# A change to a kernel

A Trainium2 kernel in Tile for eight cores. Each change is traced through the code before it is run; then its result is given, and at the end why.

## The reference

~~~python
import numpy as np
import jax
import jax.numpy as jnp
def _softmax(x, axis=-1):
    return jax.nn.softmax(x, axis=axis)
def _gelu(x):
    return jax.nn.gelu(x, approximate=True)
def _silu(x):
    return jax.nn.silu(x)
def _sigmoid(x):
    return jax.nn.sigmoid(x)
def _layernorm(x, axis=-1, eps=1e-05):
    m = jnp.mean(x, axis=axis, keepdims=True)
    v = jnp.var(x, axis=axis, keepdims=True)
    return (x - m) / jnp.sqrt(v + eps)
def _scatter_add(tgt, idx, src, axis=0):
    return tgt.at[idx].add(src)
def _segment_sum(src, seg, n):
    return jax.ops.segment_sum(src, seg, n)
kernel_name = 'mk_flamingo_gated_d1_seqx_r4_2f8323'
def setup_float32(seed: int=0):
    np.random.seed(seed)
    _w = jnp.asarray
    def _rec_inputs():
        import jax
        import jax.numpy as jnp
        _rk = jax.random.key(0)
        x = -7.109e-05 + 0.9999 * jax.random.normal(jax.random.fold_in(_rk, 1), (16, 128, 1024), jnp.float32)
        _lenS = 128 - jax.random.randint(jax.random.fold_in(_rk, 7), (16,), 0, max(1, 128 // 4) + 1, jnp.int32)
        _lenS2 = 128 - jax.random.randint(jax.random.fold_in(_rk, 8), (16,), 0, max(1, 128 // 4) + 1, jnp.int32)
        _ctx_4096P = jax.random.normal(jax.random.fold_in(_rk, 11), (16, 16, 1024), jnp.float32)
        _ctx_4096c = jax.random.dirichlet(jax.random.fold_in(_rk, 511), 0.3 * jnp.ones((16,), jnp.float32), (16, 128))
        _ctx_4096t = jnp.einsum('bsk,bkd->bsd', _ctx_4096c, _ctx_4096P)
        _ctx_4096t = _ctx_4096t * jax.lax.rsqrt(jnp.mean(jnp.square(_ctx_4096t)) + 1e-12) * 0.953939
        ctx_4096 = -2.6191e-05 + 0.999952 * (_ctx_4096t + 0.3 * jax.random.normal(jax.random.fold_in(_rk, 611), (16, 128, 1024), jnp.float32))
        _g = jax.random.normal(jax.random.fold_in(_rk, 9001), (2, 1), jnp.float32)
        _g = jnp.sign(_g) * jnp.maximum(jnp.abs(_g), 1.0) + (_g == 0) * 1.0
        g_xattn = _g[0]
        g_ffn = _g[1]
        return (x, ctx_4096, g_xattn, g_ffn)
    x, ctx_4096, g_xattn, g_ffn = _rec_inputs()
    def _L0_xattn_setup():
        import jax, jax.numpy as jnp
        import numpy as np
        TEXT_DIM = 1024
        FEATURE_DIM = 1024
        def _xavier_uniform(key, shape):
            fan_in, fan_out = (shape[1], shape[0])
            limit = float(np.sqrt(6.0 / (fan_in + fan_out)))
            return jax.random.uniform(key, shape, jnp.float32, -limit, limit)
        key = jax.random.key(0)
        k1, k2, k3, k4 = jax.random.split(key, 4)
        text = jax.random.normal(k1, (8, 512, TEXT_DIM), jnp.float32)
        features = jax.random.normal(k2, (8, 144, FEATURE_DIM), jnp.float32)
        Wq = _xavier_uniform(k3, (FEATURE_DIM, TEXT_DIM))
        bq = jnp.zeros((FEATURE_DIM,), jnp.float32)
        Wk = _xavier_uniform(k4, (FEATURE_DIM, FEATURE_DIM))
        bk = jnp.zeros((FEATURE_DIM,), jnp.float32)
        return {'text': text, 'features': features, 'Wq': Wq, 'bq': bq, 'Wk': Wk, 'bk': bk}
    _L0_xattn_all = _L0_xattn_setup()
    _L0_xattn_in = {k: v for k, v in _L0_xattn_all.items() if k in ('Wq', 'bq', 'Wk', 'bk')}
    del _L0_xattn_all
    def _L0_ffn_setup():
        import jax, jax.numpy as jnp
        import numpy as np
        IN_F = 1024
        OUT_F = 1024
        RANK = 8
        NUM_EXPERTS = 64
        TOP_K = 16
        ROUTER_DIM = 16
        ALPHA = 32
        SCALING = ALPHA / TOP_K
        BOTTLENECK = NUM_EXPERTS * RANK
        key = jax.random.key(0)
        ks = jax.random.split(key, 5)
        x = jax.random.normal(ks[0], (4, 1024, IN_F), dtype=jnp.float32)
        bound_a = float(np.sqrt(6.0 / IN_F))
        A_w = jax.random.uniform(ks[1], (BOTTLENECK, IN_F), jnp.float32, -bound_a, bound_a)
        B_w = jax.random.normal(ks[2], (OUT_F, BOTTLENECK), dtype=jnp.float32) * 0.02
        Wq_w = jax.random.normal(ks[3], (ROUTER_DIM, IN_F), dtype=jnp.float32) * 0.02
        keys = jax.random.normal(ks[4], (NUM_EXPERTS, ROUTER_DIM), dtype=jnp.float32) * 0.01
        return {'x': x, 'A_w': A_w, 'B_w': B_w, 'Wq_w': Wq_w, 'keys': keys}
    _L0_ffn_all = _L0_ffn_setup()
    _L0_ffn_in = {k: v for k, v in _L0_ffn_all.items() if k in ('A_w', 'B_w', 'Wq_w', 'keys')}
    del _L0_ffn_all
    return {'x': x, 'ctx_4096': ctx_4096, 'g_xattn': g_xattn, 'g_ffn': g_ffn, 'L0_xattn_Wq': _L0_xattn_in['Wq'], 'L0_xattn_bq': _L0_xattn_in['bq'], 'L0_xattn_Wk': _L0_xattn_in['Wk'], 'L0_xattn_bk': _L0_xattn_in['bk'], 'L0_ffn_A_w': _L0_ffn_in['A_w'], 'L0_ffn_B_w': _L0_ffn_in['B_w'], 'L0_ffn_Wq_w': _L0_ffn_in['Wq_w'], 'L0_ffn_keys': _L0_ffn_in['keys']}
def reference_float32(x, ctx_4096, g_xattn, g_ffn, L0_xattn_Wq, L0_xattn_bq, L0_xattn_Wk, L0_xattn_bk, L0_ffn_A_w, L0_ffn_B_w, L0_ffn_Wq_w, L0_ffn_keys):
    import jax
    import jax.numpy as jnp
    def _L0_xattn_ref(text, features, Wq, bq, Wk, bk):
        import jax, jax.numpy as jnp
        import numpy as np
        TEXT_DIM = 1024
        FEATURE_DIM = 1024
        def _xavier_uniform(key, shape):
            fan_in, fan_out = (shape[1], shape[0])
            limit = float(np.sqrt(6.0 / (fan_in + fan_out)))
            return jax.random.uniform(key, shape, jnp.float32, -limit, limit)
        Q = jnp.einsum('btx,dx->btd', text, Wq) + bq
        K = jnp.einsum('bpx,dx->bpd', features, Wk) + bk
        scale = 1.0 / jnp.sqrt(jnp.asarray(K.shape[-1], K.dtype))
        scores = jnp.einsum('btd,bpd->btp', Q, K) * scale
        attn = jax.nn.softmax(scores, axis=-1)
        attended = jnp.einsum('btp,bpd->btd', attn, features)
        return attended
    def _L0_ffn_ref(x, A_w, B_w, Wq_w, keys):
        import jax, jax.numpy as jnp
        import numpy as np
        IN_F = 1024
        OUT_F = 1024
        RANK = 8
        NUM_EXPERTS = 64
        TOP_K = 16
        ROUTER_DIM = 16
        ALPHA = 32
        SCALING = ALPHA / TOP_K
        BOTTLENECK = NUM_EXPERTS * RANK
        q = jnp.einsum('bsd,rd->bsr', x, Wq_w)
        scores = jnp.einsum('bsr,er->bse', q, keys)
        top_vals, top_idx = jax.lax.top_k(scores, TOP_K)
        top_w = jax.nn.softmax(top_vals, axis=-1)
        gate = jnp.sum(jax.nn.one_hot(top_idx, NUM_EXPERTS, dtype=top_w.dtype) * top_w[..., None], axis=-2)
        z = jnp.einsum('bsd,nd->bsn', x, A_w)
        z = z.reshape(*z.shape[:-1], NUM_EXPERTS, RANK)
        z_gated = (z * gate[..., None]).reshape(*z.shape[:-2], BOTTLENECK)
        out = jnp.einsum('bsn,on->bso', z_gated, B_w) * SCALING
        return out
    x = x + jnp.tanh(g_xattn[0]) * _L0_xattn_ref(_layernorm(x, axis=-1), ctx_4096, L0_xattn_Wq, L0_xattn_bq, L0_xattn_Wk, L0_xattn_bk)
    x = x + jnp.tanh(g_ffn[0]) * _L0_ffn_ref(_layernorm(x, axis=-1), L0_ffn_A_w, L0_ffn_B_w, L0_ffn_Wq_w, L0_ffn_keys)
    return x
_drawn_inputs = setup_float32
def setup_float32(seed=0):
    import zlib
    import numpy as np
    out = dict(_drawn_inputs(seed))
    spreads = {'L0_xattn_bq': (0.0, 0.52), 'L0_xattn_bk': (0.0, 0.8)}
    factors = {}
    for name, (base, spread) in spreads.items():
        noise = np.random.default_rng([zlib.crc32(name.encode()), seed]).standard_normal(out[name].shape)
        drawn = base * np.exp(spread * noise) if base else spread * noise
        out[name] = jnp.asarray(drawn.astype(out[name].dtype))
    for name, factor in factors.items():
        out[name] = (out[name] * factor).astype(out[name].dtype)
    return out
def setup_inputs():
    return {k: jnp.asarray(v).astype(jnp.bfloat16) for k, v in setup_float32(0).items()}
def reference(**inputs):
    out = reference_float32(**{k: v.astype(jnp.float32) for k, v in inputs.items()})
    return jax.tree.map(lambda v: v.astype(jnp.bfloat16), out)
~~~

## The kernel

This version passes the check below.

~~~python
import concourse.bass as bass
from concourse import mybir
from concourse.libnrt import (
    PhysicalAddress,
    get_dma_mask_from_physical,
    logical_to_physical_core_id,
)
from concourse.masks import make_identity
BF = mybir.dt.bfloat16
F32 = mybir.dt.float32
AF = mybir.ActivationFunctionType
OP = mybir.AluOpType
AX = mybir.AxisListType
EPS = 1e-5
NEG = -3.0e38
ALL8 = ("core_a", "core_b", "hbm")
def input_shard_spec():
    return {
        "x": (ALL8, None, None),
        "ctx_4096": (ALL8, None, None),
        "L0_xattn_Wq": (None, ("core_a", "core_b")),
        "L0_xattn_Wk": (None, "hbm"),
        "L0_ffn_A_w": (ALL8, None),
        "L0_ffn_B_w": (ALL8, None),
    }
def _to_rank0(arm):
    rank = arm.logical % 8
    me = int(arm) % 128
    dst = logical_to_physical_core_id(arm.logical - rank, arm.node_id_4, trn_type="TRN2")
    pa = PhysicalAddress.from_phys(dst)
    return rank, pa, get_dma_mask_from_physical(me, dst)
def kernel(tc, ins, outs):
    nc = tc.nc
    x, ctx = ins["x"], ins["ctx_4096"]
    Wq, Wk = ins["L0_xattn_Wq"], ins["L0_xattn_Wk"]
    bq = ins["L0_xattn_bq"]
    A, B = ins["L0_ffn_A_w"], ins["L0_ffn_B_w"]
    Wr, keys = ins["L0_ffn_Wq_w"], ins["L0_ffn_keys"]
    gx, gf = ins["g_xattn"], ins["g_ffn"]
    out = outs[0]
    GROUPS = [list(range(8))]
    PIECES = ((0, 0, 512), (0, 512, 512), (1, 0, 256), (1, 512, 512), (1, 256, 256))
    HEAD = ((1, 2, 1), (2, 5, 2), (5, 7, 1), (3, 4, 1), (7, 8, 1))
    PART = ((1, 3, 1), (4, 7, 1), (3, 8, 4))
    TAIL = ((1, 2, 1), (2, 5, 2), (5, 7, 1), (3, 8, 4))
    RUNS = [[range(*g) for g in gs] for gs in (HEAD, HEAD, PART, TAIL, PART)]
    with (
        tc.sbuf_pool(name="main", bufs=1) as sb,
        tc.sbuf_pool(name="work", bufs=2) as wk,
        tc.psum_pool(name="ps", bufs=1) as ps,
        tc.psum_pool(name="acc", bufs=1) as pacc,
    ):
        m_cols = (128, 128, 256)
        mall = [sb.tile([128, 8, 2 * n + n // 128], BF, name=f"mall{j}") for j, n in enumerate(m_cols)]
        wall_a = sb.tile([128, 8, 512], BF, name="wall_a")
        wall_b = sb.tile([128, 8, 512], BF, name="wall_b")
        gat = [
            [sb.tile([128, len(g), PIECES[p][2]], BF, name=f"gat{p}_{g[0]}") for g in RUNS[p]] for p in range(5)
        ]
        wq_sb = sb.tile([128, 8, 256], BF, name="wq_sb")
        wk_sb = [sb.tile([128, 8, 256], BF, name=f"wk_sb{c}") for c in range(2)]
        bq_sb = sb.tile([128, 8], BF, name="bq_sb")
        xs = [sb.tile([128, 1024], BF, name=f"xs{b}") for b in range(2)]
        cs = [sb.tile([128, 1024], BF, name=f"cs{b}") for b in range(2)]
        a_sb = sb.tile([64, 1024], BF, name="a_sb")
        b_sb = sb.tile([128, 512], BF, name="b_sb")
        wr_sb = sb.tile([16, 1024], BF, name="wr_sb")
        key_sb = sb.tile([128, 128], BF, name="key_sb")
        g_sb = sb.tile([128, 2], BF, name="g_sb")
        ac = sb.tile([128, 1024], BF, name="ac")
        wrc = sb.tile([128, 1024], BF, name="wrc")
        warm = sb.tile([128, 512], BF, name="warm")
        for t in (warm, key_sb, ac, wrc):
            nc.vector.memset(t[:], 0.0)
        wq_v = Wq.rearrange("(p k) c -> p k c", k=8)
        wk_v = Wk.rearrange("(p k) c -> p k c", k=8)
        k_lo, k_hi = slice(0, 4), slice(4, 8)
        nc.sync.dma_start(wk_sb[0][:, k_lo, :], wk_v[:, k_lo, 0:256])
        nc.scalar.dma_start(wq_sb[:, k_lo, :], wq_v[:, k_lo, :])
        nc.sync.dma_start(wk_sb[0][:, k_hi, :], wk_v[:, k_hi, 0:256])
        nc.scalar.dma_start(wq_sb[:, k_hi, :], wq_v[:, k_hi, :])
        nc.scalar.dma_start(bq_sb[:], bq.rearrange("(p k) -> p k", k=8))
        nc.sync.dma_start(xs[0][:], x[0])
        nc.sync.dma_start(wk_sb[1][:, k_lo, :], wk_v[:, k_lo, 256:512])
        nc.sync.dma_start(wk_sb[1][:, k_hi, :], wk_v[:, k_hi, 256:512])
        nc.sync.dma_start(xs[1][:], x[1])
        nc.scalar.preload_act_table_set("natural_log_exp_and_others")
        nc.sync.dma_start(wr_sb[:], Wr[:, :])
        nc.sync.dma_start(key_sb[0:64, 0:16], keys[:, :])
        nc.sync.dma_start(g_sb[:, 0:1], gx[:].partition_broadcast(128))
        nc.sync.dma_start(g_sb[:, 1:2], gf[:].partition_broadcast(128))
        eps_t = sb.tile([128, 1], F32, name="eps_t")
        nc.vector.memset(eps_t[:], EPS)
        ident = sb.tile([128, 128], BF, name="ident")
        make_identity(nc, ident[:])
        turn, held = [0], set()
        def next_bank():
            while True:
                turn[0] = (turn[0] + 1) % 4
                if turn[0] not in held:
                    return f"bank{turn[0]}"
        x2p = [[pacc.tile([128, 512], F32, name=f"x2_{b}{h}") for h in range(2)] for b in range(2)]
        with tc.collective(
            replica_groups=GROUPS,
            shared_outs=[t[:] for t in (*mall, wall_a, wall_b, *(t for g in gat for t in g))],
            sems=5 + sum(len(runs) for runs in RUNS),
        ) as cc:
            s_m, s_wa, s_wb = cc.sems[0:3], cc.sems[3], cc.sems[4]
            s_g, at = [], 5
            for runs in RUNS:
                s_g.append(cc.sems[at : at + len(runs)])
                at += len(runs)
            def clear_banks():
                for i in range(7):
                    b, h = divmod(i % 4, 2)
                    nc.tensor.matmul(x2p[b][h][:], warm[:, 0:128], warm[:], start=True, stop=True)
            def keep_warm(n):
                pw = ps.tile([128, 512], F32, name="pw", tag=next_bank())
                for _ in range(n):
                    nc.tensor.matmul(pw[:], warm[:, 0:128], warm[:], start=True, stop=True)
            def m_acc(c, i):
                return x2p[0][0][:, i * 256 : (i + 1) * 256] if c == 0 else x2p[1][i][:, 0:256]
            def m_mm(c, k0, k1):
                for k in range(k0, k1):
                    for i in range(2):
                        nc.tensor.matmul(
                            m_acc(c, i), wq_sb[:, k, i * 128 : (i + 1) * 128], wk_sb[c][:, k, :],
                            start=False, stop=(k == 7), skip_group_check=True,
                        )
            def m_send(j, between=()):
                c, n = (0, 128) if j < 2 else (1, 256)
                c0 = 128 * j if j < 2 else 0
                mine = sb.tile([128, 2 * n + n // 128], BF, name=f"mine{j}")
                if c == 0:
                    nc.scalar.copy(
                        mine[:, 0:256].rearrange("p (i n) -> p i n", i=2),
                        x2p[0][0][:].rearrange("p (i n) -> p i n", i=2)[:, :, c0 : c0 + 128],
                    )
                else:
                    for i in range(2):
                        nc.scalar.copy(mine[:, i * 256 : (i + 1) * 256], m_acc(c, i))
                for f in between:
                    f()
                pu = ps.tile([128, 2], F32, name=f"pu{j}", tag=next_bank())
                for y in range(n // 128):
                    for k in range(8):
                        nc.tensor.matmul(
                            pu[:, y : y + 1], wk_sb[c][:, k, c0 + y * 128 : c0 + (y + 1) * 128], bq_sb[:, k : k + 1],
                            start=(k == 0), stop=(k == 7),
                        )
                nc.scalar.mul(mine[:, 2 * n : 2 * n + n // 128], pu[:, 0 : n // 128], 1.0 / 32)
                inc = cc.remote_dma_broadcast_einops(mall[j][:], mine[:], remote_sem=s_m[j], repeat="R p f -> S p R f")
                cc.wait_inc(s_m[j], inc, acquire=[mall[j][:]])
            xnT = sb.tile([128, 8, 2, 128], BF, name="xnT")
            rstd1 = [sb.tile([128, 1], F32, name=f"rstd1_{b}") for b in range(2)]
            h1 = [sb.tile([128, 1], F32, name=f"hl_{b}") for b in range(2)]
            st1 = [sb.tile([128, 2, 6], F32, name=f"st{b}") for b in range(2)]
            mv1 = [sb.tile([128, 2], F32, name=f"mv{b}") for b in range(2)]
            xn = [sb.tile([128, 1024], BF, name=f"xn{b}") for b in range(2)]
            def ln1_stats(b, h):
                nc.vector.bn_stats(st1[b][:, h, :], xs[b][:, h * 512 : (h + 1) * 512])
            def ln1_rstd(b):
                nc.vector.bn_aggr(mv1[b][:], st1[b][:].rearrange("p a b -> p (a b)"))
                ln = wk.tile([128, 1], F32, name="ln")
                nc.scalar.activation(ln[:], mv1[b][:, 1:2], AF.Ln, bias=eps_t[:])
                nc.scalar.activation(rstd1[b][:], ln[:], AF.Exp, scale=-0.5)
                nc.scalar.mul(h1[b][:], ln[:], 0.5)
            def ln1_xn(b):
                nc.vector.tensor_scalar(xn[b][:], xs[b][:], mv1[b][:, 0:1], rstd1[b][:], OP.subtract, OP.mult)
            def xn_trans(b):
                px = [ps.tile([128, 4, 128], BF, name=f"px{j}", tag=next_bank()) for j in range(2)]
                for k in range(8):
                    nc.tensor.transpose(px[k // 4][:, k % 4, :], xn[b][:, k * 128 : (k + 1) * 128], ident[:])
                nc.vector.tensor_copy(xnT[:, 0:4, b, :], px[0][:])
                (nc.vector.tensor_copy if b else nc.scalar.copy)(xnT[:, 4:8, b, :], px[1][:])
            wm_a = sb.tile([128, 512], BF, name="wm_a")
            wm_b = sb.tile([128, 512], BF, name="wm_b")
            asum = sb.tile([64, 1], F32, name="asum")
            def a_sum():
                nc.scalar.activation(ac[0:64, :], a_sb[:], AF.Identity, accum_out=asum[:])
            def a_center():
                nc.vector.tensor_scalar(asum[:], asum[:], 1.0 / 1024, None, OP.mult)
                nc.vector.tensor_scalar(ac[0:64, :], a_sb[:], asum[:], None, OP.subtract)
            def a_share():
                pa = ps.tile([128, 8, 64], F32, name="pa", tag=next_bank())
                for k in range(8):
                    nc.tensor.matmul(pa[:, k, :], ac[:, k * 128 : (k + 1) * 128], ident[:, 0:64], start=True, stop=True)
                nc.vector.tensor_copy(wm_a[:], pa[:].rearrange("p k n -> p (k n)"))
                inc = cc.remote_dma_broadcast_einops(wall_a[:], wm_a[:], remote_sem=s_wa, repeat="R p f -> S p R f")
                cc.wait_inc(s_wa, inc, acquire=[wall_a[:]])
            def b_share():
                pb = ps.tile([128, 4, 128], BF, name="pb", tag=next_bank())
                for k in range(4):
                    nc.tensor.transpose(pb[:, k, :], b_sb[:, k * 128 : (k + 1) * 128], ident[:])
                nc.scalar.mul(wm_b[:], pb[:].rearrange("p k n -> p (k n)"), tg[:, 1:2])
            def b_send():
                inc = cc.remote_dma_broadcast_einops(wall_b[:], wm_b[:], remote_sem=s_wb, repeat="R p f -> S p R f")
                cc.wait_inc(s_wb, inc, acquire=[wall_b[:]])
            gT = sb.tile([128, 8, 256], BF, name="gT")
            uf = [sb.tile([128, 2, n // 128], F32, name=f"uf{j}") for j, n in enumerate(m_cols)]
            flip = [0]
            T = [dict(), dict()]
            def g_tile(h, yy, b, act=None, bank=None, k0=0, k1=8):
                j, y2 = (yy, 0) if yy < 2 else (2, yy - 2)
                fresh = bank is not None
                if fresh:
                    c0 = 256 + h * 128
                    pg = x2p[1][bank][:, c0 : c0 + 128]
                elif k0:
                    pg = T[b]["pg", h, yy]
                else:
                    pg = ps.tile([128, 128], F32, name="pg", tag=next_bank())[:]
                T[b]["pg", h, yy] = pg
                for k in range(k0, k1):
                    ab, i = divmod(k, 2)
                    c0 = i * m_cols[j] + y2 * 128
                    nc.tensor.matmul(
                        pg, mall[j][:, ab * 2 + h, c0 : c0 + 128], xnT[:, k, b, :],
                        start=(k == 0 and not fresh), stop=(k == 7), skip_group_check=fresh,
                    )
                if k1 < 8:
                    return
                dst = gT[:, h * 4 + yy, b * 128 : (b + 1) * 128]
                flip[0] ^= 1
                if act is not None:
                    flip[0] = act
                if flip[0]:
                    nc.scalar.activation(dst, pg, AF.Identity, bias=uf[j][:, h, y2 : y2 + 1], scale=1.0 / 32)
                else:
                    nc.vector.tensor_scalar(dst, pg, 1.0 / 32, uf[j][:, h, y2 : y2 + 1], OP.mult, OP.add)
            cT = sb.tile([128, 8, 2, 128], BF, name="cT")
            def c_trans(b, j):
                pc = ps.tile([128, 4, 128], BF, name=f"pc{j}", tag=next_bank())
                for k in range(4):
                    c0 = (4 * j + k) * 128
                    nc.tensor.transpose(pc[:, k, :], cs[b][:, c0 : c0 + 128], ident[:])
                T[b]["pc"] = pc
                if not (b and j):
                    c_evac(b, j)
            def c_evac(b, j):
                (nc.scalar.copy if j else nc.vector.tensor_copy)(cT[:, 4 * j : 4 * j + 4, b, :], T[b]["pc"][:])
            tg = sb.tile([128, 2], F32, name="tg")
            tgr = [sb.tile([128, 1], F32, name=f"tgr{b}") for b in range(2)]
            def gates():
                neg1 = sb.tile([128, 2], F32, name="neg1")
                nc.gpsimd.memset(neg1[:], -1.0)
                nc.gpsimd.tensor_scalar(tg[:], g_sb[:], 40.0, None, OP.min)
                nc.scalar.activation(tg[:], tg[:], AF.Exp, scale=2.0)
                nc.gpsimd.tensor_scalar(tg[:], tg[:], 1.0, None, OP.add)
                nc.gpsimd.tensor_tensor(tg[:], tg[:], neg1[:], OP.pow)
                nc.gpsimd.tensor_scalar(tg[:], tg[:], -2.0, 1.0, OP.mult, OP.add)
                for b in range(2):
                    nc.gpsimd.tensor_scalar(tgr[b][:], tg[:, 0:1], rstd1[b][:], None, OP.mult)
                nc.gpsimd.tensor_scalar(tg[:, 1:2], tg[:, 1:2], 2.0, None, OP.mult)
            rsum = sb.tile([16, 1], F32, name="rsum")
            keyT = sb.tile([128, 64], BF, name="keyT")
            wrT = sb.tile([128, 8, 64], BF, name="wrT")
            def router_sum():
                nc.scalar.activation(wrc[0:16, :], wr_sb[:], AF.Identity, accum_out=rsum[:])
            def router_weights():
                nc.gpsimd.tensor_scalar(rsum[:], rsum[:], 1.0 / 1024, None, OP.mult)
                nc.gpsimd.tensor_scalar(wrc[0:16, :], wr_sb[:], rsum[:], None, OP.subtract)
            def router_keys_mm():
                T[0]["pk"] = pk = ps.tile([128, 64], F32, name="pk", tag=next_bank())
                nc.tensor.matmul(pk[:], key_sb[:], ident[:, 0:64], start=True, stop=True)
            def router_keys():
                nc.vector.tensor_copy(keyT[:], T[0]["pk"][:])
            def router_weights_mm():
                pr = ps.tile([128, 8, 64], F32, name="pr", tag=next_bank())
                for k in range(8):
                    nc.tensor.matmul(pr[:, k, :], wrc[:, k * 128 : (k + 1) * 128], keyT[:], start=True, stop=True)
                nc.scalar.copy(wrT[:], pr[:])
            def scores(b):
                d = T[b]
                d["pS"] = pS = ps.tile([128, 128], F32, name="pS", tag=next_bank())
                for k in range(8):
                    nc.tensor.matmul(
                        pS[:], gT[:, k, b * 128 : (b + 1) * 128], cT[:, k, b, :], start=(k == 0), stop=(k == 7)
                    )
            def row_max(b):
                T[b]["nmx"] = nmx = wk.tile([128, 1], F32, name="nmx")
                nc.vector.reduce_max(nmx[:], T[b]["pS"][:], axis=AX.X, negate=True)
            def softmax(b):
                d = T[b]
                nmx = d["nmx"]
                P = wk.tile([128, 128], BF, name="P")
                rs = wk.tile([128, 1], F32, name="rs")
                nc.scalar.activation(P[:], d["pS"][:], AF.Exp, bias=nmx[:], accum_out=rs[:])
                ri = wk.tile([128, 1], F32, name="ri")
                nc.vector.reciprocal(ri[:], rs[:])
                d["Pn"] = Pn = [wk.tile([128, 128], BF, name=f"Pn{j}") for j in range(2)]
                for j in (1, 0):
                    nc.vector.tensor_scalar(Pn[j][:], P[:], ri[:], tg[:, 0:1] if j else tgr[b][:], OP.mult, OP.mult)
            def x_part(b, h, eng):
                copy = nc.scalar.copy if eng == "act" else nc.vector.tensor_copy
                copy(x2p[b][h][:], xs[b][:, h * 512 : (h + 1) * 512])
            def p_trans(b, j):
                d = T[b]
                PT = d.setdefault("PT", [None, None])
                PT[j] = wk.tile([128, 128], BF, name=f"PT{j}")
                pT = ps.tile([128, 128], BF, name="pT", tag=next_bank())
                nc.tensor.transpose(pT[:], d["Pn"][j][:], ident[:])
                nc.vector.tensor_copy(PT[j][:], pT[:])
            def y_acc(b, h):
                acc = x2p[1][h] if not b else (x2p[0][0] if h else T[0]["pz"])
                return acc[:].rearrange("p (k t) -> p k t", k=4)
            def xn_part(b, h):
                nc.scalar.copy(y_acc(b, h), xnT[:, h * 4 : h * 4 + 4, b, :])
            def y_mm(b, h):
                d = T[b]
                if not h:
                    d["yT"] = wk.tile([128, 8, 128], BF, name="yT")
                pt = y_acc(b, h)
                for k in range(4):
                    c0 = (h * 4 + k) * 128
                    nc.tensor.matmul(
                        pt[:, k, :], cs[b][:, c0 : c0 + 128], d["PT"][0][:],
                        start=False, stop=True, skip_group_check=True,
                    )
                nc.scalar.copy(d["yT"][:, h * 4 : h * 4 + 4, :], pt)
            def x2_mm(b):
                for h in range(2):
                    nc.tensor.matmul(
                        x2p[b][h][:], T[b]["PT"][1][:], cs[b][:, h * 512 : (h + 1) * 512],
                        start=False, stop=True, skip_group_check=True,
                    )
            def stats2(b):
                d = T[b]
                st2 = wk.tile([128, 2, 6], F32, name="st2")
                for h in range(2):
                    nc.vector.bn_stats(st2[:, h, :], x2p[b][h][:])
                mv2 = wk.tile([128, 2], F32, name="mv2")
                ln2 = wk.tile([128, 1], F32, name="ln2")
                d["f"] = f = wk.tile([128, 1], F32, name="f")
                nc.vector.bn_aggr(mv2[:], st2[:].rearrange("p a b -> p (a b)"))
                nc.scalar.activation(ln2[:], mv2[:, 1:2], AF.Ln, bias=eps_t[:])
                nc.scalar.activation(f[:], ln2[:], AF.Exp, scale=-0.5, bias=h1[b][:])
            def ctx_router():
                pC = ps.tile([128, 64], F32, name="pC", tag=next_bank())
                for k in range(8):
                    nc.tensor.matmul(pC[:], cT[:, k, 1, :], wrT[:, k, :], start=(k == 0), stop=(k == 7))
                T[1]["cr"] = cr = sb.tile([128, 64], BF, name="cr")
                nc.scalar.copy(cr[:], pC[:])
            def x_router():
                T[1]["pR"] = pR = ps.tile([128, 64], F32, name="pR", tag=next_bank())[:]
                for k in range(8):
                    nc.tensor.matmul(
                        pR, xnT[:, k, 1, :], wrT[:, k, :], start=(k == 0), stop=False
                    )
            def p_router():
                nc.tensor.matmul(
                    T[1]["pR"], T[1]["PT"][0][:], T[1]["cr"][:], start=False, stop=True
                )
            def router_mm(b):
                d = T[b]
                pR = ps.tile([128, 64], F32, name="pR", tag=next_bank())[:]
                d["pR"] = pR
                for k in range(8):
                    nc.tensor.matmul(pR, d["yT"][:, k, :], wrT[:, k, :], start=(k == 0), stop=(k == 7))
            def top16(b):
                d = T[b]
                pR = d["pR"]
                m8 = wk.tile([128, 2, 8], F32, name="m8")
                r2 = wk.tile([128, 64], F32, name="r2")
                d["r3"] = r3 = wk.tile([128, 64], F32, name="r3")
                d["rm"] = rm = wk.tile([128, 64], F32, name="rm")
                nc.vector.max(m8[:, 0, :], pR)
                nc.vector.match_replace(r2[:], m8[:, 0, :], pR, NEG)
                nc.vector.tensor_scalar(rm[:], pR, m8[:, 0, 0:1], None, OP.subtract)
                nc.vector.max(m8[:, 1, :], r2[:])
                nc.vector.match_replace(r3[:], m8[:, 1, :], r2[:], NEG)
            def zmm(b, j):
                d = T[b]
                if b:
                    d[f"pz{j}"] = ps.tile([128, 256], F32, name=f"pz{j}", tag=next_bank())[:]
                else:
                    if not j:
                        d["pz"] = ps.tile([128, 512], F32, name="pz", tag=next_bank())
                        held.add(turn[0])
                    d[f"pz{j}"] = d["pz"][:, j * 256 : (j + 1) * 256]
                for k in range(8):
                    nc.tensor.matmul(
                        d[f"pz{j}"], d["yT"][:, k, :], wall_a[:, 4 * j : 4 * j + 4, k * 64 : (k + 1) * 64],
                        start=(k == 0 and (b > 0 or j == 0)), stop=(k == 7), skip_group_check=not b,
                    )
            def gate_exp(b):
                d = T[b]
                d["e"] = e = wk.tile([128, 64], F32, name="e")
                nc.scalar.activation(e[:], d["rm"][:], AF.Exp, scale=d["f"][:])
            def gate(b):
                d = T[b]
                ge = wk.tile([128, 64], F32, name="ge")
                gs = wk.tile([128, 1], F32, name="gs")
                nc.vector.scalar_tensor_tensor(ge[:], d["r3"][:], -1.0e38, d["e"][:], OP.is_lt, OP.mult, accum_out=gs[:])
                gi = wk.tile([128, 1], F32, name="gi")
                nc.vector.reciprocal(gi[:], gs[:])
                nc.vector.tensor_scalar(ge[:], ge[:], d["f"][:], None, OP.mult)
                d["zg"] = zg = [wk.tile([128, 32, 8], BF, name=f"zg{j}") for j in range(2)]
                d["gi"], d["ge"] = gi, ge
            def gate_z(b, j):
                d = T[b]
                nc.vector.scalar_tensor_tensor(
                    d["zg"][j][:], d[f"pz{j}"].rearrange("p (e r) -> p e r", r=8), d["gi"][:],
                    d["ge"][:, 32 * j : 32 * j + 32].unsqueeze(2).to_broadcast([128, 32, 8]), OP.mult, OP.mult,
                )
            def gate_trans(b, j):
                d = T[b]
                d[f"zT{j}"] = zT = wk.tile([128, 2, 128], BF, name=f"zT{j}")
                pq = ps.tile([128, 2, 128], BF, name="pq", tag=next_bank())
                zf = d["zg"][j][:].rearrange("p e r -> p (e r)")
                for k in range(2):
                    nc.tensor.transpose(pq[:, k, :], zf[:, k * 128 : (k + 1) * 128], ident[:])
                (nc.vector.tensor_copy if j else nc.scalar.copy)(zT[:], pq[:])
            def out_mm(b, c0, n, k0=0, k1=4):
                for k in range(k0, k1):
                    nc.tensor.matmul(
                        x2p[b][c0 // 512][:, c0 % 512 : c0 % 512 + n], T[b][f"zT{k // 2}"][:, k % 2, :],
                        wall_b[:, c0 // 128 : (c0 + n) // 128, k * 128 : (k + 1) * 128],
                        start=False, stop=(k == 3), skip_group_check=True,
                    )
            res = [sb.tile([128, 1024], BF, name=f"res{b}") for b in range(2)]
            def send(p, eng):
                b, c0, n = PIECES[p]
                r = res[b][:, c0 : c0 + n]
                copy = nc.scalar.copy if eng == "act" else nc.vector.tensor_copy
                copy(r, x2p[b][c0 // 512][:, c0 % 512 : c0 % 512 + n])
                for arm in tc.SwitchCoreId([mybir.EngineType.Pool]):
                    rank, pa_, mask = _to_rank0(arm)
                    if rank:
                        g = next(i for i, run in enumerate(RUNS[p]) if rank in run)
                        cc.remote_dma(
                            gat[p][g][:, RUNS[p][g].index(rank), :], r, remote_sem=s_g[p][g],
                            pid=pa_.pnc, routing_id=pa_.rid, dma_engine_mask=mask,
                        )
                    else:
                        for run, sem, t in zip(RUNS[p], s_g[p], gat[p]):
                            total = 0
                            for q in run:
                                src = logical_to_physical_core_id(arm.logical + q, arm.node_id_4, trn_type="TRN2")
                                total += bin(get_dma_mask_from_physical(src, int(arm) % 128)).count("1")
                            cc.wait_inc(sem, total, acquire=[t[:]])
            ov = out.rearrange("(r b) t d -> b t r d", b=2)
            def store_own(b, c0, n):
                (nc.scalar if b else nc.sync).dma_start(out[b][:, c0 : c0 + n], res[b][:, c0 : c0 + n])
            def store(p):
                b, c0, n = PIECES[p]
                for run, t in zip(RUNS[p], gat[p]):
                    nc.sync.dma_start(
                        ov[b, :, run[0] : run[-1] + 1 : run.step, c0 : c0 + n], t[:],
                        cond=(pid == 0), bounds_check="skip_entire_dma",
                    )
            L0 = ((0, 0), (1, 0), (0, 1), (1, 1))
            L1 = ((0, 2), (1, 2), (0, 3), (1, 3))
            with tc.manual_schedule():
                clear_banks()
                m_mm(0, 0, 8)
                ln1_stats(0, 0)
                ln1_stats(0, 1)
                m_send(0)
                m_send(1)
                nc.gpsimd.memset(a_sb[0:1, 0:1], 0.0)
                nc.sync.dma_start(a_sb[:], A[:, :])
                pid = nc.sync.partition_id()
                ln1_rstd(0)
                m_mm(1, 0, 8)
                ln1_xn(0)
                ln1_stats(1, 0)
                m_send(2, [lambda: xn_trans(0)])
                for b in range(2):
                    nc.gpsimd.memset(cs[b][0:1, 0:1], 0.0)
                    nc.sync.dma_start(cs[b][:], ctx[b])
                nc.gpsimd.memset(b_sb[0:1, 0:1], 0.0)
                nc.sync.dma_start(b_sb[:], B[:, :])
                nc.vector.tensor_copy(uf[0][:], mall[0][:, 0:2, 256:257])
                ln1_stats(1, 1)
                ln1_rstd(1)
                g_tile(*L0[0], 0, 0, None, 0, 4)
                g_tile(*L0[1], 0, 1, None, 0, 4)
                g_tile(*L0[0], 0, 0, None, 4, 8)
                nc.vector.tensor_copy(uf[1][:], mall[1][:, 0:2, 256:257])
                ln1_xn(1)
                g_tile(*L0[1], 0, 1, None, 4, 8)
                a_sum()
                g_tile(*L0[2], 0, 0)
                g_tile(*L0[3], 0, 1, None, 0, 4)
                xn_trans(1)
                g_tile(*L0[3], 0, 1, None, 4, 8)
                router_keys_mm()
                router_keys()
                a_center()
                gates()
                g_tile(*L0[0], 1, 0, 0)
                router_sum()
                xn_part(0, 0)
                router_weights()
                g_tile(*L0[1], 1, 0, 1)
                a_share()
                nc.vector.tensor_copy(uf[2][:], mall[2][:, 0:2, 512:514])
                x_part(0, 0, "dve")
                g_tile(*L1[0], 0, 0)
                xn_part(0, 1)
                g_tile(*L1[1], 0, 1)
                g_tile(*L1[2], 0, 1)
                g_tile(*L1[3], 0, 0)
                c_trans(0, 0)
                x_part(0, 1, "dve")
                c_trans(0, 1)
                b_share()
                b_send()
                g_tile(*L0[2], 1, 0, None, 0, 4)
                scores(0)
                row_max(0)
                g_tile(*L0[2], 1, 0, None, 4, 8)
                softmax(0)
                g_tile(*L0[3], 1, 1)
                router_weights_mm()
                g_tile(*L1[0], 1, 1)
                p_trans(0, 1)
                p_trans(0, 0)
                c_trans(1, 0)
                x2_mm(0)
                y_mm(0, 0)
                y_mm(0, 1)
                stats2(0)
                g_tile(*L1[1], 1, 0)
                c_trans(1, 1)
                router_mm(0)
                top16(0)
                nc.vector.memset(x2p[1][1][:, 384:512], 0.0)
                zmm(0, 0)
                zmm(0, 1)
                gate_exp(0)
                c_evac(1, 1)
                x_part(1, 0, "act")
                gate(0)
                gate_z(0, 0)
                gate_z(0, 1)
                g_tile(*L1[2], 1, 1)
                g_tile(*L1[3], 1, 1, 1)
                gate_trans(0, 0)
                gate_trans(0, 1)
                x_part(1, 1, "act")
                scores(1)
                row_max(1)
                softmax(1)
                xn_part(1, 0)
                out_mm(0, 0, 512)
                send(0, "act")
                store_own(0, 0, 512)
                store(0)
                ctx_router()
                xn_part(1, 1)
                p_trans(1, 1)
                out_mm(0, 512, 512, 0, 1)
                p_trans(1, 0)
                out_mm(0, 512, 512, 1, 2)
                x2_mm(1)
                y_mm(1, 0)
                held.clear()
                y_mm(1, 1)
                x_router()
                p_router()
                stats2(1)
                out_mm(0, 512, 512, 2, 4)
                zmm(1, 0)
                top16(1)
                gate_exp(1)
                send(1, "act")
                store_own(0, 512, 512)
                store(1)
                gate(1)
                gate_z(1, 0)
                zmm(1, 1)
                gate_trans(1, 0)
                gate_z(1, 1)
                gate_trans(1, 1)
                out_mm(1, 0, 256)
                send(2, "act")
                store_own(1, 0, 256)
                out_mm(1, 512, 512)
                send(3, "act")
                store_own(1, 512, 512)
                out_mm(1, 256, 256)
                send(4, "dve")
                store_own(1, 256, 256)
                store(2)
                store(3)
                store(4)
~~~

## The check

Each version is built for the chip and then run in the instruction-level simulator with its race detector on. The run must end, and the outputs must be finite and agree with the reference within bounds. A version can fail by a data race, a semaphore race, a deadlock, NaN or inf, wrong values, a read of memory that it has not written, or a refusal by the build. The simulator fills memory that was never written with NaN and refuses most reads of bytes that still belong to an earlier tile. Tile gives a tile its slot at its first write; tiles of one tag take their slots in the order in which the code first writes them, while other ready work may be reordered; a deadlock over slots is found when the kernel is built. The race detector takes semaphore waits and drains, with what follows from them, as order. Queue order serves between TensorE's matmuls and transposes, except in the row-tile case below; on another engine it does not order a compute instruction's write after an earlier compute instruction's read, whatever the distance. It also counts as data races, when nothing orders them, two engines on one PSUM bank and 32-partition quadrant, reads included; two matmuls from different row tiles of one tiling mode into one bank and quadrant; and two Pool instructions in which different Q7 cores both read or both write the same 16 partitions, the cores being counted from each operand's start partition. A wait on an engine's compute instruction covers its earlier compute instructions. Most reads of SBUF or PSUM bytes last written under another tensor's name are refused, padding included.

## Change 1, to the kernel above

~~~diff
--- before.py
+++ after.py
@@ -64,13 +64,12 @@
         cs = [sb.tile([128, 1024], BF, name=f"cs{b}") for b in range(2)]
         a_sb = sb.tile([64, 1024], BF, name="a_sb")
         b_sb = sb.tile([128, 512], BF, name="b_sb")
-        wr_sb = sb.tile([16, 1024], BF, name="wr_sb")
+        wr_sb = sb.tile([128, 1024], BF, name="wr_sb")
         key_sb = sb.tile([128, 128], BF, name="key_sb")
         g_sb = sb.tile([128, 2], BF, name="g_sb")
         ac = sb.tile([128, 1024], BF, name="ac")
-        wrc = sb.tile([128, 1024], BF, name="wrc")
         warm = sb.tile([128, 512], BF, name="warm")
-        for t in (warm, key_sb, ac, wrc):
+        for t in (warm, key_sb, ac, wr_sb):
             nc.vector.memset(t[:], 0.0)
         wq_v = Wq.rearrange("(p k) c -> p k c", k=8)
         wk_v = Wk.rearrange("(p k) c -> p k c", k=8)
@@ -85,7 +84,7 @@
         nc.sync.dma_start(wk_sb[1][:, k_hi, :], wk_v[:, k_hi, 256:512])
         nc.sync.dma_start(xs[1][:], x[1])
         nc.scalar.preload_act_table_set("natural_log_exp_and_others")
-        nc.sync.dma_start(wr_sb[:], Wr[:, :])
+        nc.sync.dma_start(wr_sb[0:16, :], Wr[:, :])
         nc.sync.dma_start(key_sb[0:64, 0:16], keys[:, :])
         nc.sync.dma_start(g_sb[:, 0:1], gx[:].partition_broadcast(128))
         nc.sync.dma_start(g_sb[:, 1:2], gf[:].partition_broadcast(128))
@@ -255,21 +254,39 @@
             rsum = sb.tile([16, 1], F32, name="rsum")
             keyT = sb.tile([128, 64], BF, name="keyT")
             wrT = sb.tile([128, 8, 64], BF, name="wrT")
+            wr_raw = sb.tile([128, 8, 64], F32, name="wr_raw")
+            wr_junk = sb.tile([16, 1024], BF, name="wr_junk")
+            wr_shift = sb.tile([128, 64], F32, name="wr_shift")
+            wr_mean = sb.tile([128, 2, 128], BF, name="wr_mean")
             def router_sum():
-                nc.scalar.activation(wrc[0:16, :], wr_sb[:], AF.Identity, accum_out=rsum[:])
+                nc.scalar.activation(wr_junk[:], wr_sb[0:16, :], AF.Identity, accum_out=rsum[:])
+            def router_means():
+                hi, lo = wr_mean[0:16, 0, :], wr_mean[0:16, 1, :]
+                nc.gpsimd.memset(wr_mean[:], 0.0)
+                nc.gpsimd.tensor_scalar(rsum[:], rsum[:], 1.0 / 1024, None, OP.mult)
+                nc.gpsimd.tensor_scalar(hi, hi, rsum[:], None, OP.add)
+                nc.gpsimd.tensor_scalar(lo, hi, -1.0, rsum[:], OP.mult, OP.add)
+            def router_keys_mm():
+                T[0]["pk"] = pk = x2p[0][0][:, 0:64]
+                nc.tensor.matmul(pk, key_sb[:], ident[:, 0:64], start=False, stop=True, skip_group_check=True)
+            def router_keys():
+                nc.vector.tensor_copy(keyT[:], T[0]["pk"])
+            def router_raw():
+                pr = x2p[0][1][:].rearrange("p (k n) -> p k n", k=8)
+                for k in range(8):
+                    nc.tensor.matmul(
+                        pr[:, k, :], wr_sb[:, k * 128 : (k + 1) * 128], keyT[:],
+                        start=False, stop=True, skip_group_check=True,
+                    )
+                nc.scalar.copy(wr_raw[:], pr)
             def router_weights():
-                nc.gpsimd.tensor_scalar(rsum[:], rsum[:], 1.0 / 1024, None, OP.mult)
-                nc.gpsimd.tensor_scalar(wrc[0:16, :], wr_sb[:], rsum[:], None, OP.subtract)
-            def router_keys_mm():
-                T[0]["pk"] = pk = ps.tile([128, 64], F32, name="pk", tag=next_bank())
-                nc.tensor.matmul(pk[:], key_sb[:], ident[:, 0:64], start=True, stop=True)
-            def router_keys():
-                nc.vector.tensor_copy(keyT[:], T[0]["pk"][:])
-            def router_weights_mm():
-                pr = ps.tile([128, 8, 64], F32, name="pr", tag=next_bank())
-                for k in range(8):
-                    nc.tensor.matmul(pr[:, k, :], wrc[:, k * 128 : (k + 1) * 128], keyT[:], start=True, stop=True)
-                nc.scalar.copy(wrT[:], pr[:])
+                pm = ps.tile([128, 64], F32, name="pm", tag=next_bank())
+                for i in range(2):
+                    nc.tensor.matmul(pm[:], wr_mean[:, i, :], keyT[:], start=(i == 0), stop=(i == 1))
+                nc.scalar.copy(wr_shift[:], pm[:])
+                nc.gpsimd.tensor_tensor(
+                    wrT[:], wr_raw[:], wr_shift[:].unsqueeze(1).to_broadcast([128, 8, 64]), OP.subtract
+                )
             def scores(b):
                 d = T[b]
                 d["pS"] = pS = ps.tile([128, 128], F32, name="pS", tag=next_bank())
@@ -465,7 +482,7 @@
                 m_mm(1, 0, 8)
                 ln1_xn(0)
                 ln1_stats(1, 0)
-                m_send(2, [lambda: xn_trans(0)])
+                m_send(2, [router_keys_mm, lambda: xn_trans(0)])
                 for b in range(2):
                     nc.gpsimd.memset(cs[b][0:1, 0:1], 0.0)
                     nc.sync.dma_start(cs[b][:], ctx[b])
@@ -474,25 +491,25 @@
                 nc.vector.tensor_copy(uf[0][:], mall[0][:, 0:2, 256:257])
                 ln1_stats(1, 1)
                 ln1_rstd(1)
+                router_keys()
                 g_tile(*L0[0], 0, 0, None, 0, 4)
                 g_tile(*L0[1], 0, 1, None, 0, 4)
                 g_tile(*L0[0], 0, 0, None, 4, 8)
                 nc.vector.tensor_copy(uf[1][:], mall[1][:, 0:2, 256:257])
                 ln1_xn(1)
                 g_tile(*L0[1], 0, 1, None, 4, 8)
+                router_raw()
                 a_sum()
                 g_tile(*L0[2], 0, 0)
                 g_tile(*L0[3], 0, 1, None, 0, 4)
                 xn_trans(1)
                 g_tile(*L0[3], 0, 1, None, 4, 8)
-                router_keys_mm()
-                router_keys()
                 a_center()
                 gates()
                 g_tile(*L0[0], 1, 0, 0)
                 router_sum()
                 xn_part(0, 0)
-                router_weights()
+                router_means()
                 g_tile(*L0[1], 1, 0, 1)
                 a_share()
                 nc.vector.tensor_copy(uf[2][:], mall[2][:, 0:2, 512:514])
@@ -513,7 +530,7 @@
                 g_tile(*L0[2], 1, 0, None, 4, 8)
                 softmax(0)
                 g_tile(*L0[3], 1, 1)
-                router_weights_mm()
+                router_weights()
                 g_tile(*L1[0], 1, 1)
                 p_trans(0, 1)
                 p_trans(0, 0)
~~~

### Trace

1. Hunks in the diff's order.
 - `wr_sb` grows to 128 partitions and replaces `wrc` in the memset loop; `wrc` goes.
 - The Wr load targets `wr_sb[0:16, :]`.
 - New SBUF tiles: `wr_raw` (F32), `wr_junk`, `wr_shift`, `wr_mean`.
 - `router_sum` writes `wr_junk`; `router_means` is new on Pool.
 - `router_keys_mm` and `router_keys` leave the rotating tags for `x2p[0][0][:, 0:64]`, with `start=False`.
 - `router_raw` uses all of `x2p[0][1]`, `start=False`.
 - `router_weights` takes one rotating bank, `pm`, and subtracts on Pool.
 - Schedule: keys matmul inside `m_send(2)`; `router_keys` after `ln1_rstd(1)`; `router_raw` before `a_sum`; the old places change or vanish.

2. Who writes `wr_sb` before its readers? `nc.vector.memset(t[:], 0.0)` covers all 128 partitions, then the DMA lays Wr on rows 0 to 15. Both touch the tile, so Tile orders the load after the memset. `router_raw` reads 128 rows: 16 real, 112 zero. `router_sum` reads rows 0 to 15 only. Nothing unwritten is read.

3. The algebra. `wrT` should be the sum over r of (Wr[r,d] − mean_r)·key[e,r]. `router_raw` gives the Wr·key part. `pm` is `wr_mean` transposed times `keyT`, with hi and lo added over i = 0 (`start=True`) and i = 1 (`stop=True`). Every column of `wr_mean[0:16, i, :]` holds the same mean, so `pm[d, e]` is the shift for every d, and broadcasting over k fits [128, 8, 64]. Given a right `keyT`, the split is right.

4. Pool operands. `hi` is 0 + rsum in bf16; `lo` is −hi + rsum, the rounding remainder. All are SBUF; `rsum` is [16,1] F32. The PSUM reads of `pr` and `pm` are on ScalarE, so the rule that GpSimd never touches PSUM is kept. Every Pool operand starts at partition 0, so core k stays on partitions 16k to 16k+15, and rows 0 to 15 of `wr_mean` are core 0's in the memset and in both later operations. `wr_junk` is written only, as the activation's main output. That part closes.

5. State of the `x2p` banks. `clear_banks` runs i = 0 to 6 with `divmod(i % 4, 2)`: (0,0), (0,1), (1,0), (1,1), (0,0), (0,1), (1,0). Each is a 512-column matmul of the zero tile `warm` with `start=True`. Afterwards every bank is zero with all its written-bits set. By the Trainium skill's PSUM page, a matmul without the first flag adds where the bit is set. So a `start=False` matmul that should start from zero needs its target columns still to be zero.

6. `router_raw` on `x2p[0][1]`: has anything written there since? `m_acc` returns `x2p[0][0]` for c = 0 and `x2p[1][i][:, 0:256]` for c = 1; neither is (0,1). Fresh `g_tile` calls use `x2p[1][bank]`. `x_part(0, 1, "dve")` comes later. With k = 0, columns 0 to 63; k = 3, 192 to 255; k = 7, 448 to 511: disjoint, each added to zero. The later `x_part` overwrites data and leaves the bits set, so `x2_mm(0)` still adds. No trouble here.

7. The same question for `router_keys_mm`, on `x2p[0][0][:, 0:64]`. `m_mm(0, 0, 8)` ran earlier: k = 0, i = 0 adds `wq_sb[:, 0, 0:128]` against `wk_sb[0][:, 0, :]` into columns 0:256; i = 1 takes 256:512; by k = 7 the bank holds the full 1024-term product of Wq and Wk. `m_send(0)` and `m_send(1)` read it with `nc.scalar.copy`, which changes neither data nor bits. `m_mm(1, 0, 8)` goes to `x2p[1][0]` and `x2p[1][1]`. `m_send(2)` copies from those, then runs `between`, whose first entry is `router_keys_mm`.

8. Does any line zero `x2p[0][0]` between? The only memset on an `x2p` tile is `x2p[1][1][:, 384:512]`, much later and on another bank. The first overwrite of `x2p[0][0]` is `x_part(0, 0, "dve")`, after `router_keys`. The bits are still set, so the keys matmul adds: column e on partition p becomes M[p, e] + key[e, p], for e = 0 to 63. `router_keys` copies that sum to `keyT`.

9. Do the stray values reach the output? Rows 16 to 127 of `keyT` are polluted too, but meet zero rows of `wr_sb` and `wr_mean`. Rows 0 to 15 meet the real weights. Xavier entries have limit sqrt(6/2048) ≈ 0.054, variance about 0.00098; 1024 products give M a spread near 0.031, while keys are drawn with 0.01. So the router sees keys buried under noise three times their size, in `wrT`, hence in `ctx_router`, `x_router`, `p_router` and `router_mm`. The top 16 of 64 experts is then close to a random choice.

10. Size at the output. z has spread about 1.4; 128 kept values weighted near 1/16 and multiplied by B's 0.02, over sqrt(128), times 2, give about 0.04 per element, times a tanh gate of at least 0.76. With mostly other experts the error is of that size, on outputs of order one: a few per cent, with far larger single elements. It is finite. The check's bounds are not printed; this is beyond bf16 rounding and occasional boundary swaps.

11. Order and hazards in the moved pieces. PE's keys matmul is after the ScalarE copies of `x2p[0][0]`, a dependency Tile tracks; `router_keys` on VectorE waits for the matmul, and `x_part(0, 0, "dve")` is a tracked write after that read. `key_sb` and `ident` are written before use. `router_raw` waits on `keyT`, already queued; no cycle forms.

12. Bank rotation. Dropping `pk` removes one `next_bank()` after the second `xn_trans`. `a_share` now takes the slot `pk` had, whose previous user, the `g_tile` of `L0[2]`, is evacuated before. Later turns shift by one uniformly, `held` included; `pm` replaces `pr` one for one. Split `g_tile` calls meet at most two intervening allocations. No slot deadlock appears.

13. Weighing. The `x2p[0][1]` accumulation, the Pool work and the rotation hold. The keys matmul adding onto the leftover Wq·Wk product in `x2p[0][0]` occurs on every schedule, raises no error, and corrupts the routing on every core. The forecast is finite but wrong outputs; the remaining doubt is only whether the bounds are wide enough to hide an expert branch of a few per cent.

Verdict before the run: it gives wrong values (chance of passing: 8 in 100).

### Result

The version gave wrong values.

~~~text
AssertionError: relative error 4.629045e-02 > 2e-2
assert 0.046290452155925525 < 0.02
~~~

## Trying a fix

Steps 7 to 9 found this fault. The relative error 4.629045e-02 against the bound 2e-2 fits step 10's few per cent of lost expert branch: `router_keys_mm` adds `key_sb` onto the product left in `x2p[0][0]`. It needs columns still zero since `clear_banks`.

~~~diff
--- before.py
+++ after.py
@@ -268,5 +268,5 @@
                 nc.gpsimd.tensor_scalar(lo, hi, -1.0, rsum[:], OP.mult, OP.add)
             def router_keys_mm():
-                T[0]["pk"] = pk = x2p[0][0][:, 0:64]
+                T[0]["pk"] = pk = x2p[1][0][:, 384:448]
                 nc.tensor.matmul(pk, key_sb[:], ident[:, 0:64], start=False, stop=True, skip_group_check=True)
             def router_keys():
~~~

Columns 384:448 of `x2p[1][0]` stay zero with their bits set: `m_mm(1, 0, 8)` fills 0:256, and the fresh `g_tile` there takes 256:384. `router_keys` reads before `xn_part(0, 0)` overwrites the bank. ScalarE's copy in `m_send(2)`, the keys matmul and VectorE's read now share one bank, which Tile serializes. No slot or tile is added. A rounding difference or a hidden fault in the Pool work is the small remaining risk. Chance of passing: 92 in 100.

The patched version passed the check.

The run shows in the simulator that 384:448 of `x2p[1][0]` is a sound place; it was not run on a chip, nor were the change's other hunks tested alone. The patch cures the fault and keeps the change. The keys matmul now shares a bank with `m_send(2)`'s copy for i = 0 and waits for it. By the code, a rotating tile with `start=True` should also serve, for one more bank turn (not run).

## Why change 1 failed

The deciding rule is on the Trainium skill's PSUM page: without the first flag a matmul adds where the written-bit is set, and nothing raises an error. Reading a bank out changes neither its data nor its bits. Before the change these lines were protected by a `pk` tile of their own from the rotating tags, written with `start=True`, which overwrites whatever the tile's columns held. A chip would be harmed as well (not run): the page's measured rule is the same addition.

The trace in hindsight. Steps 7 and 8 decided it and hold. Step 9's 0.031 recounts as sqrt(1024) × 0.054²/3, and step 10's 0.04 as 1.4/16 × 0.02 × sqrt(128) × 2. Step 10 left the bounds open; the message settles that at 2e-2. The patched version keeps `x2p[0][1]` for `router_raw`, the Pool work and the bank rotation unchanged, so its pass supports steps 4, 6 and 12 in the simulator. No second fault showed.

To carry over. When a matmul with `start=False` that should start from zero is moved into a borrowed PSUM bank, list every write, by any engine, into those exact columns since they were last zeroed. Where the written-bits are set it adds to whatever is there, and having been read out does not empty the columns.
